# A change to a kernel

A Trainium2 kernel in raw Bass. Each change is traced through the code before it is run; then its result is given, and at the end why.

## The kernel

This version passes the check below. Parts that the changes do not touch are left out, as marked.

~~~python
from contextlib import ExitStack
import concourse.bass as bass
from concourse import mybir
F32 = mybir.dt.float32
F32R = mybir.dt.float32r
U32 = mybir.dt.uint32
ALU = mybir.AluOpType
ACT = mybir.ActivationFunctionType
AXX = mybir.AxisListType.X
P = 128
D = 128
HEADS = 4
# ... lines 13 to 16 left out
C = 32
Q = P // C
# ... lines 19 to 23 left out
def bc(ap, axis, n):
    v = ap.unsqueeze(axis)
    shape = list(v.shape)
    shape[axis] = n
    return v.to_broadcast(shape)
class Chain:
    def __init__(self, eng, sem):
        self.eng, self.sem, self.base, self.k = eng, sem, 0, 0
# ... lines 32 to 35 left out
    def link(self, ins):
        self.mark(ins)
        self.wait()
    def wait(self, k=None):
        self.eng.wait_ge(self.sem, self.base + (self.k if k is None else k))
    def enter(self, i, per):
        self.done, self.per, self.k = self.base + self.k, per, 0
        self.base = i * per + self.done
    def leave(self, n):
        assert self.k == self.per, f"{self.k} links in the body, {self.per} stated"
        self.base, self.k = self.done + n * self.per, 0
def hybrid_kernel(nc, ap, out, phases=4):
    assert phases == 4
    B, L, _ = ap["hidden"].shape
    NB = B * L // P
    BPB = L // P
    E, _, HID = ap["w_fc"].shape
    HC = HID // P
    GB = 4
    GT = GB * P
    NT = (2 * B * L - E) // GT + E
    CAP = B * L + GT
    SPARE = E * CAP
    ROW = D + 2 * E
    TO = D + E
    IR = 8
    WB = 4 * HID + 2 * E
    BF, BP, OH = 4 * HID, 4 * HID + HC, 4 * HID + E
    XB = 4
    GPB = BPB // GB
    assert GPB == 2 and B == 2 * Q and L == B * P
    CG = BPB // 2
    NCK = L // C
# ... lines 69 to 71 left out
    ctx = ExitStack()
    with ctx:
        delta_ctx = ExitStack()
        def sb(name, shape, dt=F32):
            return ctx.enter_context(nc.sbuf_tensor(name, [P] + shape, dt))
        def sb1(name, shape, dt=F32):
            return delta_ctx.enter_context(nc.sbuf_tensor(name, [P] + shape, dt))
        def sem(name):
            return ctx.enter_context(nc.semaphore(name))
        ps = ctx.enter_context(nc.psum_tensor("ps", [P, 8, 512], F32))
        x = sb("x", [NB, D])
# ... lines 83 to 86 left out
        neg_half = sb("neg_half", [NB])
        e_col = sb("e_col", [1])
        iota8 = sb("iota8", [E])
        ids = sb("ids", [NB])
        first = sb("first", [E])
# ... lines 92 to 108 stand in the diff
        router = sb("router", [P])
        routerT = sb("routerT", [E])
        bfc_rows = sb("bfc_rows", [P])
        bpr_rows = sb("bpr_rows", [P])
        cst = sb("cst", [E, 2 * E])
        before = sb("before", [P])
# ... lines 115 to 118 left out
        pool_unused = sb("pool_unused", [4])
        rstd = sb("rstd", [BPB])
        y = sb("y", [BPB, D])
        r_stats = sb("r_stats", [BPB, 6])
        r_mv = sb("r_mv", [BPB, 2])
# ... lines 124 to 133 stand in the diff
        idx = sb("idx", [BPB, 8], U32)
        idxf = sb("idxf", [BPB, 2])
        dlt = sb("dlt", [BPB])
        tnh = sb("tnh", [BPB])
        w12 = sb("w12", [2, BPB])
        oh = sb("oh", [2, BPB, E])
        ohw = sb("ohw", [2, BPB, E])
        hit = sb("hit", [BPB, E])
        tot = sb("tot", [E, BPB])
        run = sb("run", [2, E, BPB])
        pos = sb("pos", [E, BPB])
        at = sb("at", [2, BPB, E])
# ... lines 146 to 151 stand in the diff
        gs = sb1("gs", [4, BPB, HEADS * DV])
        th = sb1("th", [BPB, HEADS])
        beta = sb1("beta", [BPB, HEADS])
        nbeta = sb1("nbeta", [BPB, HEADS])
        sq = sb1("sq", [BPB, KQ])
        ss = sb1("ss", [BPB, 2 * HEADS])
        rn = sb1("rn", [BPB, 2 * HEADS])
        kn = sb1("kn", [3, BPB, KW])
        qn = sb1("qn", [BPB, KW])
        R = sb1("R", [2, BPB, HEADS, RH])
        kT = sb1("kT", [CG, P])
        qT = sb1("qT", [3, CG, P])
        kqm = sb1("kqm", [CG, 2, 2, P])
        gp = sb1("gp", [3, BPB, HEADS, C])
        n_c = sb1("n_c", [BPB, HEADS, C])
        n_p = sb1("n_p", [C, C])
        t_p = sb1("t_p", [C, C])
        prod_all = sb1("prod", [2 * SUB * SUB])
        prod = prod_all[:, :].rearrange("p (b m l) -> p b m l", b=2, m=SUB)
        prod2 = prod_all[:, :].rearrange("p (m l) -> p m l", m=SUB)
        t_c = sb1("t_c", [BPB, HEADS, C])
        u = sb1("u", [2, BPB, HEADS * DV])
        wk = sb1("wk", [2, 2, KW])
        wT = sb1("wT", [2, CG, P])
        vp = sb1("vp", [2, 2, HEADS * DV])
        S = sb1("S", [2, Q, 2 * DV])
        oq = sb1("oq", [2, 2, HEADS * DV])
        o = sb1("o", [2, BPB, HEADS * DV])
        osq = sb1("osq", [GB, P])
        ro = sb1("ro", [2, GB * HEADS])
        oT = sb1("oT", [GT])
        def flat(v):
            return v.rearrange("p s t -> p (s t)")
        def diagonal_blocks(t, i, what):
# ... lines 186 to 190 left out
            return bass.AP(tensor=t[:, :, :].tensor, offset=t[:, :, :].offset + start,
                           ap=[list(t[:, :, :].ap[0]), [SUB * C + SUB, 2]] + dims)
        delta_ctx.close()
        n_e = sb("n_e", [E])
        over = sb("over", [E, B * L // GT])
# ... lines 196 to 199 left out
        in_e = sb("in_e", [NT + 1, E])
        in_f = sb("in_f", [NT + 1, E])
        tab = sb("tab", [2, NT + 1])
        tab_u = sb("tab_u", [2, NT + 1], U32)
        end_u = sb("end_u", [E], U32)
        hidf = sb("hidf", [HC, GT])
        lin_ctx = ExitStack()
        lin = lin_ctx.enter_context(nc.sbuf_tensor("lin", [P, 4, L], F32))
        l_yT, l_r0, l_r1, l_x = (lin[:, k, :] for k in range(4))
        l_r = (l_r0, l_r1)
        seq = lin_ctx.enter_context(nc.sbuf_tensor("seq", [P, 6, B, 1 + P], F32))
        l_kv, l_u1, l_u2, l_k0, l_k1, l_dec = (seq[:, k] for k in range(6))
        l_k = (l_k0, l_k1)
        rs1 = lin_ctx.enter_context(nc.sbuf_tensor("rs1", [P, 2 * L], F32))
        lin_ctx.close()
        wb = sb("wb", [XB, WB], F32R)
        xt = sb("xt", [XB, GB, ROW])
        yTh = sb("yTh", [2, GT], F32R)
        yTl = sb("yTl", [2, GT], F32R)
        hidh = sb("hidh", [2, HC, GT], F32R)
        hidl = sb("hidl", [2, HC, GT], F32R)
        out_t = sb("out_t", [2, GT])
        orow = sb("orow", [2, GB, D])
        wsel = sb("wsel", [GB, 2, E])
        wts = sb("wts", [IR, GB, 2])
# ... lines 225 to 230 stand in the diff
        xs = nc.dram_tensor("xs", [SPARE + GT, ROW], F32, kind="Internal").ap()
        res = [nc.dram_tensor(f"res{m}", [2 * B * L, D], F32, kind="Internal").ap() for m in range(2)]
        SEMS = {}
        def s(name):
            if name not in SEMS:
                SEMS[name] = sem(name)
            return SEMS[name]
# ... lines 238 to 244 stand in the diff
        P_SQ, P_SS, P_POW, P_GATE, P_O, P_T, P_X = (28, 1), (29, 2), (30, 3), (31, 4), (33, 6), (34, 7), (36, 9)
        R_VAR, R_RSTD, R_Y, R_T, R_LG, R_CHOOSE, R_TANH, R_RANK, R_WEIGH, R_PLACE = 10, 11, 13, 15, 17, 18, 19, 19, 20, 21
        R_SEND = (24, 28, 32, 36)
        SLOTS = 42
        BK_O, BK_P, BK_B, BK_A = 4, 5, 6, 7
        def route_banks(g):
            return (BK_P,) * 4 if g < B else (0, 0, 1, 1)
# ... lines 252 to 268 stand in the diff
                for r in range(2):
                    for j in range(Q):
                        src = ap["hidden"][Q * r + j, g * P:(g + 1) * P, :].rearrange("(c t) d -> t c d", t=C)
                        sp.dma_start(x_g[rows_of(j), g, :, r, :], src).then_inc(s(f"x_in{g % 2}"), 16)
            load_group(0)
# ... lines 274 to 282 left out
            with nc.allow_non_contiguous_dma(reason="a few hundred 4-byte elements, once"):
                for dst, src in loads:
                    sp.dma_start(dst, src).then_inc(s("w_in"), 16)
            for g in range(1, B):
# ... lines 287 to 334 stand in the diff
                for b in range(m * B, (m + 1) * B):
# ... lines 336 to 343 stand in the diff
            moe_sync(1)
            results_sync(1)
            for b in range(B):
                sp.wait_ge(s("r_took"), B + b + 1)
                for r in range(2):
                    for j in range(Q):
                        dst = out[Q * r + j, b * P:(b + 1) * P, :].rearrange("(c t) d -> t c d", t=C)
                        sp.dma_start(dst, x_g[rows_of(j), b, :, r, :]).then_inc(s("stored"), 16)
            sp.wait_ge(s("stored"), 16 * B * B)
        @block.gpsimd
        def _(pool):
# ... lines 355 to 362 left out
            pool.affine_select(out=ident[:, :], in_=ident[:, :], compare_op=ALU.not_equal, fill=1.0,
                               base=0, pattern=[[-1, P]], channel_multiplier=1)
            t_diag = t_p[:, :, :]
            pool.affine_select(out=t_diag, in_=t_diag, compare_op=ALU.not_equal, fill=1.0,
                               base=0, pattern=[[1, C], [-1, C]], channel_multiplier=0)
            pool.iota(iota8[:, :], pattern=[[1, E]], base=0, channel_multiplier=0,
                      allow_small_or_imprecise_dtypes=True)
            pool.iota(first[:, :], pattern=[[CAP, E]], base=0, channel_multiplier=0,
                      allow_small_or_imprecise_dtypes=True)
            pool.iota(steps[:, :], pattern=[[GT, B * L // GT]], base=0, channel_multiplier=0,
# ... lines 373 to 387 stand in the diff
            ch.eng.sem_inc(s("fillers"), 1)
            for q in range(Q):
                r = slice(C * q, C * q + C)
                ins = pool.affine_select(out=m_p[r, :], in_=m_p[r, :], compare_op=ALU.is_ge, fill=0.0,
                                         base=0, pattern=[[1, C]], channel_multiplier=-1)
# ... lines 393 to 401 left out
            def stage_a(g, t):
                if t == A_NORM:
# ... lines 404 to 415 left out
            def send(g, n):
                pool.wait_ge(s("moe_slot"), g + 1)
                for k in range(2):
                    pool.indirect_dma_start(
                        xs[:, :], bass.IndirectOffsetOnAxis(slot_u[:, g % 2, k, n:n + 1], 0),
# ... lines 421 to 427 left out
            pool.wait_ge(s("w_in"), 16 * N_W)
# ... lines 429 to 434 left out
            pool.tensor_scalar(half_br[:, :], b_rkv[:, 0:1], 0.5, None, ALU.mult).then_inc(s("lam_ready"), 1)
# ... lines 436 to 446 left out
            def moe_pool(m):
                def sm(name):
                    return s(f"moe_{name}")
                for t in range(m * NT, (m + 1) * NT):
                    pool.wait_ge(sm("row"), t + 1)
                    for j in range(GB):
                        pool.indirect_dma_start(
                            res[m][:, :], bass.IndirectOffsetOnAxis(idt[:, t % IR, j:j + 1], 0),
                            orow[:, t % 2, j, :], None, bounds_check=2 * B * L - 1, oob_is_err=False).then_inc(sm(f"put{t % 2}"), 16)
# ... lines 456 to 474 left out
        def _(ve):
# ... lines 476 to 478 left out
            def variances(n0, nb, var_sem, y_sem, y_at, stats=stats, mv=mv, rstd=rstd, shift=shift):
                ve.wait_ge(s(y_sem), y_at)
                for j in range(nb):
                    ins = ve.bn_stats(stats[:, j, :], x[:, bass.ds(n0 + j, 1), :].rearrange("p a c -> p (a c)"))
# ... lines 483 to 490 left out
            def stage_l(g, t):
# ... lines 492 to 494 left out
                if g == 0 and t == L_T:
                    ve.wait_ge(s("w_in"), 16 * N_W)
# ... lines 497 to 499 left out
            def stage_a(g, t):
                for half in range(GPB):
                    hb = slice(half * GB, (half + 1) * GB)
                    if t == A_SS + 1 + half:
# ... lines 504 to 506 left out
                if t == A_SS + 3:
                    ch.wait(marks["ss"])
                    ve.tensor_scalar(ss[:, :, :], ss[:, :, :], NORM_MIN_SQ, None, ALU.max).then_inc(s("d_ss"), 1)
                for k, (dst, c0, h0) in enumerate(((kn[:, g % 3], 0, 0), (qn[:, :, :], KW, HEADS))):
                    if t == A_KN + k:
                        ve.wait_ge(s("d_rn"), g + 1)
# ... lines 513 to 531 stand in the diff
                if t in A_GRAM:
                    c = A_GRAM.index(t)
                    ve.wait_ge(s("d_gram"), g * CG + c + 1)
                    both = slice(2 * c, 2 * c + 2)
                    grams = ps[:, 0:4, 0:P].rearrange("p b (h z t) -> p b h z t", h=2, z=2)
                    ve.tensor_tensor(n_c[:, both].rearrange("p n (a h) t -> p (n a) h t", h=2), grams[:, :, :, 0],
                                     bc(nbeta[:, both].rearrange("p n (a h) -> p (n a) h", h=2), 3, C), ALU.mult)
                    ve.tensor_tensor(gp[:, g % 3, both].rearrange("p n (a h) t -> p (n a) h t", h=2), grams[:, :, :, 1],
                                     bc(bc(m_p[:, :], 1, 2), 1, 4), ALU.mult).then_inc(s("d_gp"), 1)
            def row_of_inverse(g, t, step):
# ... lines 542 to 545 left out
                if 1 <= i < C and step == 0:
# ... lines 547 to 550 left out
                    if i < SUB:
                        ins = ve.tensor_tensor(prod[:, :, 0:i, 0:i], diagonal_blocks(t_p, i, "ml"),
                                               bc(diagonal_blocks(n_p, i, "row"), 2, i), ALU.mult)
# ... lines 554 to 571 left out
            def stage_c(g, t):
                for c in range(CG):
# ... lines 574 to 578 left out
                    if k == C_V:
                        ve.wait_ge(s("d_ws"), at + 1)
                        ve.wait_ge(s("d_uw"), at + 1)
                        ve.tensor_tensor(by_pair(vp[:, at % 2]), by_pair(u[:, g % 2, both]), ps[:, 0:4, WS0:WS0 + 2 * DV],
                                         ALU.subtract).then_inc(s("d_vp"), 1)
# ... lines 584 to 596 left out
            def post(g, half, t):
# ... lines 598 to 608 left out
                if t == P_O[half]:
                    ch.wait(marks["gs"])
                    ve.wait_ge(s("d_ro"), g * GPB + half + 1)
                    ve.tensor_tensor(o4.rearrange("p n (h d) -> p (n h) d", d=DV),
                                     gs4.rearrange("p n (h d) -> p (n h) d", d=DV),
                                     bc(ro[:, half], 2, DV), ALU.mult).then_inc(s("d_og"), 1)
# ... lines 615 to 623 left out
            def choose(g):
# ... lines 625 to 632 left out
                ve.tensor_tensor(dlt[:, :], top[:, :, 1], top[:, :, 0], ALU.subtract).then_inc(s("moe_dlt"), 1)
                ch.wait(k)
                ch.link(ve.tensor_copy(idxf[:, :, :], idx[:, :, 0:2]))
                for k in range(2):
                    ins = ve.tensor_tensor(oh[:, k], bc(iota8[:, :], 1, BPB), bc(idxf[:, :, k], 2, E), ALU.is_equal)
                ch.link(ins)
                ve.tensor_tensor(hit[:, :, :], oh[:, 0], oh[:, 1], ALU.add).then_inc(s("moe_hit"), 1)
            def weigh(g):
# ... lines 641 to 645 left out
                for k in range(2):
                    ins = ve.tensor_tensor(ohw[:, k], oh[:, k], bc(w12[:, k, :], 2, E), ALU.mult)
                ch.link(ins)
                ch.mark(ve.tensor_tensor(ysc[:, g % 2, :, D:D + E], ohw[:, 0], ohw[:, 1], ALU.add))
                ch.mark(ve.scalar_tensor_tensor(ysc[:, g % 2, :, TO:TO + E], oh[:, 1], float(B * L),
                                                bc(ids[:, g % B * BPB:(g % B + 1) * BPB], 2, E), ALU.mult, ALU.add))
            def place(g):
# ... lines 653 to 655 left out
                base = first[:, :] if g % B == 0 else run[:, 1 - g % 2, :, BPB - 1]
                ch.link(ve.tensor_tensor(tot[:, :, 0], tot[:, :, 0], base, ALU.add))
# ... lines 658 to 660 left out
                ch.link(ve.tensor_tensor(pos[:, :, :], run[:, g % 2], total, ALU.subtract))
                ch.link(ve.tensor_tensor(pos[:, :, :], pos[:, :, :],
                                         ps[:, route_banks(g)[3], 0:BPB * E].rearrange("p (n e) -> p e n", n=BPB), ALU.add))
                ch.link(ve.tensor_tensor(at[:, :, :, :], oh[:, :, :, :],
                                         bc(pos[:, :, :].rearrange("p e n -> p n e"), 1, 2), ALU.mult))
                ch.link(ve.tensor_reduce(slot[:, :, :], at[:, :, :, :], AXX, ALU.add))
                if g >= 2:
                    ve.wait_ge(s(f"moe_sent{g % 2}"), 16 * 2 * BPB * (g // 2))
# ... lines 669 to 676 stand in the diff
                    choose(g)
                if t == R_WEIGH:
                    weigh(g)
# ... lines 680 to 690 stand in the diff
            for h in range(2):
                ch.link(ve.tensor_reduce(mcol[:, h, :], by_head[:, h], AXX, ALU.add))
                ve.tensor_reduce(head_of[:, h, 0:1], mcol[:, h, :], AXX, ALU.add).then_inc(s("masks"), 1)
            ve.memset(S[:, 0], 0.0).then_inc(s("d_S"), 1)
            for i in range(-3, B + 1):
# ... lines 696 to 715 left out
            def route_table(m):
                def sm(name):
                    return s(f"moe_{name}")
                def table():
                    last = run[:, 1 - B % 2, :, BPB - 1]
                    ve.tensor_copy(end_u[:, :], last).then_inc(sm("ends"), 1)
                    ch.link(ve.tensor_tensor(n_e[:, :], last, first[:, :], ALU.subtract))
                    ch.link(ve.tensor_tensor(over[:, :, :], bc(steps[:, :], 1, E), bc(n_e[:, :], 2, B * L // GT), ALU.is_lt))
                    ch.link(ve.tensor_reduce(t_e[:, :], over[:, :, :], AXX, ALU.add))
                    ch.link(ve.tensor_tensor_scan(t_end[:, :], ones_row[:, 0:E], t_e[:, :], 0.0, ALU.mult, ALU.add))
                    ch.link(ve.tensor_tensor(t_at[:, :], t_end[:, :], t_e[:, :], ALU.subtract))
                    ve.tensor_tensor(in_e[:, :, :], bc(tiles[:, :], 2, E), bc(t_at[:, :], 1, NT + 1), ALU.is_ge)
                    ve.tensor_tensor(in_f[:, :, :], bc(tiles[:, :], 2, E), bc(t_end[:, :], 1, NT + 1), ALU.is_ge)
                    ch.link(ve.scalar_tensor_tensor(row0[:, :], t_at[:, :], float(-GT), first[:, :], ALU.mult, ALU.add))
                    ch.link(ve.tensor_tensor(in_e[:, :, :], in_e[:, :, :], in_f[:, :, :], ALU.subtract))
                    ch.link(ve.tensor_tensor(in_f[:, :, :], in_e[:, :, :], bc(iota8[:, :], 1, NT + 1), ALU.mult))
                    ch.link(ve.tensor_reduce(tab[:, 1], in_f[:, :, :], AXX, ALU.add))
                    ch.link(ve.tensor_scalar(row0[:, :], row0[:, :], float(-SPARE), None, ALU.add))
                    ch.link(ve.scalar_tensor_tensor(in_f[:, :, :], bc(tiles[:, :], 2, E), float(GT), bc(row0[:, :], 1, NT + 1),
                                                    ALU.mult, ALU.add))
                    ch.link(ve.tensor_tensor(in_f[:, :, :], in_f[:, :, :], in_e[:, :, :], ALU.mult))
                    ch.link(ve.tensor_reduce(tab[:, 0], in_f[:, :, :], AXX, ALU.add))
                    ch.link(ve.tensor_scalar(tab[:, 0], tab[:, 0], float(SPARE), None, ALU.add))
                    ve.tensor_copy(tab_u[:, :, :], tab[:, :, :]).then_inc(sm("tab"), 1)
                table()
            def moe_vector(m):
                def sm(name):
                    return s(f"moe_{name}")
                def tokens_low(t):
                    ve.wait_ge(sm("yh"), t + 1)
                    if t >= 2:
                        ve.wait_ge(sm("fc"), (t - 1) * HC)
                    ve.tensor_tensor(yTl[:, t % 2, :], ps[:, 4, :], yTh[:, t % 2, :].bitcast(F32), ALU.subtract)\
                        .then_inc(sm("yl"), 1)
                def weights(t):
                    b = t % XB
                    ve.wait_ge(sm(f"w{b}"), 16 * (t // XB + 1))
                    ve.wait_ge(sm(f"x{b}"), 16 * (t // XB + 1))
                    if t >= IR:
                        ve.wait_ge(sm(f"put{t % 2}"), 16 * GB * puts(t - IR + 1, t % 2))
                    own = bc(bc(wb[:, b, OH:OH + E].bitcast(F32), 1, 2), 1, GB)
                    ch.link(ve.tensor_tensor(wsel[:, :, :, :], xt[:, b, :, D:ROW].rearrange("p j (z e) -> p j z e", z=2),
                                             own, ALU.mult))
                    ch.link(ve.tensor_reduce(wts[:, t % IR], wsel[:, :, :, :], AXX, ALU.add))
                    ve.tensor_copy(idt[:, t % IR, :], wts[:, t % IR, :, 1]).then_inc(sm("wts"), 1)
                def hidden_low(t, c):
                    ve.wait_ge(sm("hf"), t * HC + c + 1)
# ... lines 763 to 766 left out
                    ve.tensor_tensor(hidl[:, t % 2, c, :], hidf[:, c, :], hidh[:, t % 2, c, :].bitcast(F32), ALU.subtract)\
                        .then_inc(sm("lo"), 1)
                def rows(t):
# ... lines 770 to 772 left out
                    ve.tensor_tensor(orow[:, t % 2], ps[:, 6, :].rearrange("p (j c) -> p j c", j=GB),
                                     bc(wts[:, t % IR, :, 0], 2, D), ALU.mult).then_inc(sm("row"), 1)
                t0, t1 = m * NT, (m + 1) * NT
                weights(t0)
                tokens_low(t0)
                for t in range(t0, t1 + 2):
                    if t + 1 < t1:
                        weights(t + 1)
                        tokens_low(t + 1)
                    for c in range(HC):
                        if t < t1:
                            hidden_low(t, c)
                        if c == 1 and t >= t0 + 2:
                            rows(t - 2)
            ve.wait_ge(s("d_x"), GPB * B)
            route_table(0)
            moe_vector(0)
            def add_results(b):
                ve.wait_ge(s(f"r_in{b % 2}"), 16 * 2 * (b // 2 + 1))
                xb = x[:, b % B * BPB:(b % B + 1) * BPB, :]
                ch.link(ve.tensor_tensor(rs[b % 2][:, 0], rs[b % 2][:, 0], rs[b % 2][:, 1], ALU.add))
                ins = ve.tensor_tensor(xb, xb, rs[b % 2][:, 0], ALU.add)
                ins.then_inc(s("r_took"), 1)
                ve.wait_ge(s("r_took"), b + 1)
            def linrec_vector():
                def residual(b):
                    for half in range(GPB):
                        ve.wait_ge(s("l_out"), b * GPB + half + 1)
                        xg = x[:, bass.ds(b * BPB + half * GB, GB), :]
                        ve.tensor_tensor(xg, xg, ps[:, half, :].rearrange("p (n c) -> p n c", n=GB), ALU.add)\
                            .then_inc(s("l_x"), 1)
                def batch(b, p, first=False, last=False):
                    for half in range(GPB):
                        ve.wait_ge(s("l_k"), b * GPB + half + 1)
                        here = slice(Q * half, Q * half + Q)
                        ins = ve.scalar_tensor_tensor(l_kv[:, here, 1:1 + P],
                                                      ps[:, 4 + 3 * half, :].rearrange("p (q t) -> p q t", t=P),
                                                      b_rkv[:, 2:3], l_k[p][:, here, 1:1 + P], ALU.add, ALU.mult)
# ... lines 811 to 861 left out
            route_table(1)
            moe_vector(1)
            for b in range(B, 2 * B):
                add_results(b)
# ... lines 866 to 873 stand in the diff
                (bfc_rows[0:E * HC, :], ap["b_fc"].rearrange("e (c p) -> (e c) p", p=P)),
                (bpr_rows[0:E, :], ap["b_proj"]),
            ]
            with nc.allow_non_contiguous_dma(reason="a few hundred 4-byte elements, once"):
                for dst, src in loads:
                    act.dma_start(dst, src).then_inc(s("w_in"), 16)
# ... lines 880 to 883 left out
            def stage_l(g, t):
# ... lines 885 to 887 left out
                for r in range(2):
                    if t == L_T + r:
                        act.wait_ge(s("d_T"), g * GPB + r + 1)
                        tile = ps[:, BK_A, :].rearrange("p (c j t) -> p c j t", c=CG, j=Q)
                        if g + 1 < B:
                            if g >= 1:
                                act.wait_ge(s("d_conv"), (g - 1) * GPB + r + 1)
                            act.copy(yT[:, (g + 1) % 2, r, :, 0:3], tile[:, CG - 1, :, C - 3:C])
                        if g >= 2:
                            act.wait_ge(s("d_conv"), (g - 2) * GPB + r + 1)
                        act.copy(yT[:, g % 2, r, :, 3:3 + P].rearrange("p j (c t) -> p c j t", t=C), tile)\
# ... lines 899 to 904 left out
            def stage_a(g, t):
                n = t - A_PROJ
                if 0 <= n < BPB:
# ... lines 908 to 913 left out
                    act.copy(kqv[:, n, :], ps[:, bank, 0:G0])
                    act.activation(th[:, n, :], ps[:, bank, B0:NPROJ], ACT.Tanh, scale=0.5)
                    act.activation(gs[:, g % 4, n, :], ps[:, bank, G0:B0], ACT.Silu).then_inc(s("d_kqv"), 1)
                half = t - A_SQ
# ... lines 918 to 922 left out
                for z in range(2):
                    if t == A_KQT[z] + 1:
# ... lines 925 to 929 left out
                        if z == 0:
                            act.copy(kT[:, :, :], turned)
                        else:
                            if g >= 3:
                                act.wait_ge(s("d_o"), (g - 2) * CG)
                            act.copy(qT[:, g % 3], turned)
# ... lines 936 to 938 left out
            def applied(g, c):
# ... lines 940 to 945 left out
                act.copy(wk[:, c % 2].rearrange("p n (h d) -> p n h d", h=HEADS), uw[:, :, :, DV:RH])
                act.copy(u[:, g % 2, 2 * c:2 * c + 2].rearrange("p n (h d) -> p n h d", h=HEADS), uw[:, :, :, 0:DV])\
                    .then_inc(s("d_uw"), 1)
            def turned_w(g, c):
                act.wait_ge(s("d_wT"), g * CG + c + 1)
                act.copy(wT[:, g % 2, c, :], ps[:, BK_O, 0:P]).then_inc(s("d_wTs"), 1)
            def stage_c(g, t):
                for c in range(CG):
                    if t == C_AT[c] + C_V:
# ... lines 955 to 958 left out
                        act.copy(oq[:, at % 2].rearrange("p n (a d) -> p (n a) d", d=2 * DV), ps[:, 0:4, QS0:QS0 + 2 * DV])\
# ... lines 960 to 966 left out
            def post(g, half, t):
# ... lines 968 to 971 left out
                if t == P_T[half]:
                    act.wait_ge(s("d_oT"), g * GPB + half + 1)
                    act.copy(oT[:, :], ps[:, BK_P, :]).then_inc(s("d_oTs"), 1)
            def route_rows(g):
# ... lines 976 to 978 left out
                normalise(g % B * BPB, lambda j: ysc[:, g % 2, j, 0:D], r_rstd, r_shift, "moe_y")
            def route_turned(g):
                for half in range(GPB):
                    act.wait_ge(s("moe_yT"), g * GPB + half + 1)
                    act.copy(yTf[:, half * GT:(half + 1) * GT], ps[:, route_banks(g)[half], :]).then_inc(s("moe_yf"), 1)
# ... lines 984 to 986 left out
            def stage_r(g, t):
                if t == R_Y:
                    route_rows(g)
                if t == R_T:
                    route_turned(g)
# ... lines 992 to 1004 stand in the diff
                    if 0 <= i < B:
                        stage_c(i, t)
                    if 0 <= i - 1 < B:
                        post(i - 1, 1, t)
# ... lines 1009 to 1018 left out
                    if i == -3 and t == L_T + GPB:
                        act.wait_ge(s("setup_T"), 1)
                        act.copy(routerT[:, :], ps[:, 0, 0:E])
                        act.wait_ge(s("fillers"), 1)
                        act.copy(cst[:, :, 0:HC], ps[:, 0, 128:128 + E * HC].rearrange("p (e c) -> p e c", e=E))
                        act.copy(cst[:, :, HC], ps[:, 0, 256:256 + E]).then_inc(s("setup_sb"), 1)
            def moe_scalar(m):
                def sm(name):
                    return s(f"moe_{name}")
                def tokens_high(t):
                    act.wait_ge(sm("T"), t + 1)
                    if t >= 2:
                        act.wait_ge(sm("fc"), (t - 1) * HC)
                    act.copy(yTh[:, t % 2, :], ps[:, 4, :]).then_inc(sm("yh"), 1)
                def hidden(t, c):
                    act.wait_ge(sm("fc"), t * HC + c + 1)
                    if t >= 1:
                        act.wait_ge(sm("lo"), (t - 1) * HC + c + 1)
                    if c < 2 and t >= 2:
                        act.wait_ge(sm("dn"), t - 1)
                    b_col = wb[:, t % XB, BF + c:BF + c + 1].bitcast(F32)
# ... lines 1040 to 1043 left out
                def outputs(t):
# ... lines 1045 to 1047 left out
                    act.activation(out_t[:, t % 2, :], ps[:, 5, :], ACT.Identity, bias=wb[:, t % XB, BP:BP + 1].bitcast(F32))\
                        .then_inc(sm("oT"), 1)
                t0, t1 = m * NT, (m + 1) * NT
                tokens_high(t0)
                for t in range(t0, t1 + 1):
                    if t + 1 < t1:
                        tokens_high(t + 1)
                    for c in range(HC):
                        if t < t1:
# ... lines 1057 to 1062 stand in the diff
                    act.wait_ge(s("l_rstd"), b + 1)
                    normalise(b * BPB, lambda j: y[:, j, :], rstd, shift, "l_y")
                def turned(b):
                    for half in range(GPB):
                        act.wait_ge(s("l_T"), b * GPB + half + 1)
                        act.copy(l_yT[:, half * GT:(half + 1) * GT].rearrange("p (j c t) -> p c j t", j=Q, t=C),
                                 ps[:, 0, :].rearrange("p (c j t) -> p c j t", c=CG, t=C)).then_inc(s("l_yT"), 1)
                def gates(b):
                    p = b % 2
                    for half in range(GPB):
                        hs = slice(half * GT, half * GT + GT)
# ... lines 1074 to 1076 left out
                        act.activation(l_k[p][:, Q * half:Q * half + Q, 1:1 + P],
                                       ps[:, 3 + 3 * half, :].rearrange("p (q t) -> p q t", t=P),
                                       ACT.Exp, bias=b_rkv[:, 1:2]).then_inc(s("l_k"), 1)
# ... lines 1080 to 1108 left out
        def _(pe):
# ... lines 1110 to 1130 left out
            def stage_a(g, t):
                n = t - A_PROJ
# ... lines 1133 to 1143 left out
                for z in range(2):
                    if t == A_KQT[z]:
                        src = (kn[:, g % 3], qn[:, :, :])[z]
# ... lines 1147 to 1149 left out
                        for c in range(CG):
                            ins = pe.transpose(ps[:, BK_A, c * P:(c + 1) * P],
                                               src[:, 2 * c:2 * c + 2, :].rearrange("p n d -> p (n d)"), ident[:, :])
                        ins.then_inc(s("d_kqT"), 1)
                if t in A_GRAM:
                    c = A_GRAM.index(t)
# ... lines 1156 to 1191 left out
            def chunk(g, c, k):
                at = g * CG + c
                if k == 0:
# ... lines 1195 to 1198 left out
                    for left, col0 in ((wT[:, g % 2, c, :], WS0), (qT[:, g % 3, c, :], QS0)):
                        for j in range(Q):
                            for a in range(4):
                                ins = pe.matmul(ps[rows_of(j), a, col0:col0 + 2 * DV], left[rows_of(a), rows_of(j)],
# ... lines 1203 to 1228 left out
            def post(g, half, t):
# ... lines 1230 to 1236 left out
                if t == P_T[half] + 1:
                    pe.wait_ge(s("d_oTs"), g * GPB + half + 1)
                    for j in range(GB):
                        ins = pe.matmul(ps[:, BK_P, j * P:(j + 1) * P], oT[:, j * P:(j + 1) * P], wo[:, :],
                                        start=True, stop=True)
                    ins.then_inc(s("d_out"), 1)
            def route_turn(g):
                for half in range(GPB):
# ... lines 1245 to 1249 left out
                    for j in range(GB):
                        n = half * GB + j
                        pe.wait_ge(s("moe_y"), g * BPB + n + 1)
                        ins = pe.transpose(ps[:, route_banks(g)[half], j * P:(j + 1) * P], ysc[:, g % 2, n, 0:D], ident[:, :])
# ... lines 1254 to 1277 left out
            for i in range(-3, B + 1):
                for t in range(SLOTS):
# ... lines 1280 to 1293 left out
                    if i == -3 and t == L_T + GPB:
                        pe.wait_ge(s("w_in"), 16 * N_W)
                        pe.transpose(ps[:, 0, 0:E], router[0:E, :], ident[0:E, 0:E])
                        pe.transpose(ps[:, 0, 128:128 + E * HC], bfc_rows[0:E * HC, :], ident[0:E * HC, 0:E * HC])
# ... lines 1298 to 1300 left out
            def moe_tensor(m):
                def sm(name):
                    return s(f"moe_{name}")
                def turn(t):
                    pe.wait_ge(sm(f"x{t % XB}"), 16 * (t // XB + 1))
                    if t >= 1:
                        pe.wait_ge(sm("yl"), t)
                    for j in range(GB):
                        ins = pe.transpose(ps[:, 4, j * P:(j + 1) * P], xt[:, t % XB, j, 0:D], ident[:, :])
                    ins.then_inc(sm("T"), 1)
                def up(t):
                    b = t % XB
                    pe.wait_ge(sm(f"w{b}"), 16 * (t // XB + 1))
                    pe.wait_ge(sm("yl"), t + 1)
                    for c in range(HC):
                        if t >= 1:
                            pe.wait_ge(sm("hf"), (t - 1) * HC + c + 1)
                        high = wb[:, b, c * P:(c + 1) * P]
                        low = wb[:, b, HID + c * P:HID + (c + 1) * P]
# ... lines 1320 to 1322 left out
                def down(t):
                    b = t % XB
                    if t >= 1:
                        pe.wait_ge(sm("oT"), t)
                    for c in range(HC):
                        pe.wait_ge(sm("lo"), t * HC + c + 1)
                        high = wb[:, b, 2 * HID + c * P:2 * HID + (c + 1) * P]
                        low = wb[:, b, 3 * HID + c * P:3 * HID + (c + 1) * P]
                        pe.matmul(ps[:, 5, :], high, hidh[:, t % 2, c, :], start=(c == 0), stop=False)
                        pe.matmul(ps[:, 5, :], high, hidl[:, t % 2, c, :], start=False, stop=False)
                        ins = pe.matmul(ps[:, 5, :], low, hidh[:, t % 2, c, :], start=False, stop=(c == HC - 1))
                    ins.then_inc(sm("dn"), 1)
                def back(t):
                    pe.wait_ge(sm("oT"), t + 1)
# ... lines 1337 to 1341 left out
                t0, t1 = m * NT, (m + 1) * NT
                turn(t0)
                for t in range(t0, t1 + 2):
# ... lines 1345 to 1348 left out
                    if t >= t0 + 2:
                        back(t - 2)
                    if t0 < t <= t1:
                        down(t - 1)
            moe_tensor(0)
            def linrec_tensor():
                def front(b):
# ... lines 1356 to 1365 left out
                    for half in range(GPB):
# ... lines 1367 to 1369 left out
                        for t in (1, 0, 2):
                            ins = pe.matmul(ps[:, 2 + 3 * half + t, :], w_rkv[:, t * D:(t + 1) * D],
                                            l_yT[:, half * GT:(half + 1) * GT], start=True, stop=True)
                        ins.then_inc(s("l_rkv"), 1)
                def project(b, ahead):
                    pe.wait_ge(s("l_xT"), b + 2)
                    for half in range(GPB):
                        if ahead and half == 0:
                            pe.wait_ge(s("l_yT"), (b + 2) * GPB)
                        for j in range(GB):
                            n = half * GB + j
                            cols = slice(j * D, (j + 1) * D)
# ... lines 1382 to 1387 stand in the diff
                    if b >= 1:
                        route_turn(B + b - 1)
                        route_logits(B + b - 1)
                    if b + 1 < B:
# ... lines 1392 to 1401 left out
_NAMES = {
    "hidden": "L0_attn_a_hidden_states", "conv_w": "L0_attn_a_conv_w", "Wq": "L0_attn_a_Wq",
    "Wk": "L0_attn_a_Wk", "Wv": "L0_attn_a_Wv", "Wb": "L0_attn_a_Wb", "Wg": "L0_attn_a_Wg",
    "norm_w": "L0_attn_a_norm_w", "Wo": "L0_attn_a_Wo", "W_rkv": "L0_attn_b_W_rkv",
    "b_rkv": "L0_attn_b_b_rkv", "W_o": "L0_attn_b_W_o", "b_o": "L0_attn_b_b_o",
# ... lines 1407 to 1410 left out
def kernel(**inputs):
# ... lines 1412 to 1416 left out
    for short, name in _NAMES.items():
        a = np.ascontiguousarray(inputs[name])
        arrays[f"in_{short}"] = a
        aps[short] = nc.dram_tensor(f"in_{short}", a.shape, F32, kind="ExternalInput").ap()
    out = nc.dram_tensor("out_x", inputs[_NAMES["hidden"]].shape, F32, kind="ExternalOutput").ap()
# ... lines 1422 to 1424 left out
~~~

## The check

Each version is built for the chip and then run in the instruction-level simulator with its race detector on. The run must end, and the outputs must be finite and agree with the reference within bounds. A version can fail by a data race, a semaphore race, a deadlock, NaN or inf, wrong values, a read of memory that it has not written, or a refusal by the build. The simulator fills memory that was never written with NaN and refuses most reads of bytes that still belong to an earlier tile. The race detector takes semaphore waits and drains, with what follows from them, as order. Queue order serves between TensorE's matmuls and transposes, except in the row-tile case below; on another engine it does not order a compute instruction's write after an earlier compute instruction's read, whatever the distance. It also counts as data races, when nothing orders them, two engines on one PSUM bank and 32-partition quadrant, reads included; two matmuls from different row tiles of one tiling mode into one bank and quadrant; and two Pool instructions in which different Q7 cores both read or both write the same 16 partitions, the cores being counted from each operand's start partition. A wait on an engine's compute instruction covers its earlier compute instructions. Most reads of SBUF or PSUM bytes last written under another tensor's name are refused, padding included.

## Change 1, to the kernel above

~~~diff
--- before.py
+++ after.py
@@ -92,17 +92,14 @@
         restart = sb("restart", [E, BPB])
         steps = sb("steps", [B * L // GT])
         tiles = sb("tiles", [NT + 1])
-        filler = sb("filler", [GB, ROW])
+        filler = sb("filler", [ROW])
         ones_row = sb("ones_row", [P])
         conv_w = sb("conv_w", [4])
         w_all = sb("w_all", [NPROJ])
         wo = sb("wo", [D])
         norm_col = sb("norm_col", [1])
         tap = sb("tap", [4, P])
-        w_rkv = sb("w_rkv", [3 * D])
         b_rkv = sb("b_rkv", [3])
-        w_o = sb("w_o", [D])
-        bo_row = sb("bo_row", [D])
         nu_col = sb("nu_col", [1])
         ga_col = sb("ga_col", [1])
         lam = sb("lam", [4])
@@ -124,10 +121,6 @@
         r_rstd = sb("r_rstd", [BPB])
         shift = sb("shift", [BPB])
         r_shift = sb("r_shift", [BPB])
-        prep_ctx = ExitStack()
-        raw = prep_ctx.enter_context(nc.sbuf_tensor("raw", [P, 2, HID], F32))
-        hl = prep_ctx.enter_context(nc.sbuf_tensor("hl", [P, 2, HID], F32R))
-        prep_ctx.close()
         yTf = sb("yTf", [L])
         lg = sb("lg", [BPB, E])
         top = sb("top", [BPB, 8])
@@ -146,6 +139,8 @@
         slot = sb("slot", [2, BPB])
         slot_u = sb("slot_u", [2, 2, BPB], U32)
         ysc = sb("ysc", [2, BPB, ROW])
+        raw = sb1("raw", [HID])
+        hl = sb1("hl", [2, HID], F32R)
         yT = sb1("yT", [2, 2, Q, 3 + P])
         hS = sb1("hS", [CG, 2, Q, C])
         kqv = sb1("kqv", [BPB, G0])
@@ -225,6 +220,9 @@
         idt = sb("idt", [IR, GB], U32)
         rs = (hidf[:, :, :].rearrange("p c g -> p (c g)"), rs1[:, :])
         rs = tuple(v.rearrange("p (z n d) -> p z n d", z=2, d=D) for v in rs)
+        w_rkv = sb("w_rkv", [3 * D])
+        w_o = sb("w_o", [D])
+        bo_row = sb("bo_row", [D])
         l_const = sb("l_const", [2])
         carry = sb("carry", [B])
         wblob = nc.dram_tensor("wblob", [E, P, WB], F32, kind="Internal").ap()
@@ -238,7 +236,7 @@
         block = ctx.enter_context(nc.Block())
         x_g = x[:, :, :].rearrange("p (g c r) d -> p g c r d", c=CG, r=2)
         L_VAR, L_RSTD, L_Y, L_T, L_CONV, L_H = 1, 2, 4, 9, (30, 34), (33, 37)
-        A_PROJ, A_SQ, A_SS, A_NORM, A_KN, A_R, A_KQT, A_GRAM = 0, 9, 10, 13, 20, 22, (26, 28), (33, 35, 37, 39)
+        A_PROJ, A_SQ, A_SS, A_NORM, A_KN, A_RV, A_RK, A_KQT, A_GRAM = 0, 9, 10, 13, 20, 23, 25, (26, 28), (33, 35, 37, 39)
         B_INV, B_TC = 1, 32
         UW, WT = ((34, 37), (9, 13)), ((36, 39), (11, 15))
         C_AT, C_V, C_KV, C_S, C_PV, C_O = (0, 10, 20, 30), 1, 2, 3, 2, 5
@@ -252,17 +250,20 @@
         WS0, QS0, KV0 = 0, 2 * DV, 0
         def rows_of(k):
             return slice(C * k, C * k + C)
-        N_W = 20
+        N_W = 17
         N_PREP = 2 * E
+        PREP = (16, 38)
+        def prep_piece(i, t):
+            return 2 * (i + 2) + PREP.index(t) if t in PREP and 0 <= i + 2 < E else None
         def puts(t, p):
             return (t + 1 - p) // 2
         def prep_in(sp, k):
             e, kind = divmod(k, 2)
-            if k >= 2:
-                sp.wait_ge(s("p_lo"), k - 1)
+            if k >= 1:
+                sp.wait_ge(s("p_lo"), k)
             src = ap["w_proj"][e].rearrange("(c p) n -> p c n", p=P) if kind else ap["w_fc"][e]
-            dst = raw[:, k % 2, :].rearrange("p (c n) -> p c n", c=HC) if kind else raw[:, k % 2, :]
-            sp.dma_start(dst, src).then_inc(s(f"p_in{k % 2}"), 16)
+            dst = raw[:, :].rearrange("p (c n) -> p c n", c=HC) if kind else raw[:, :]
+            sp.dma_start(dst, src).then_inc(s("p_in"), 16)
         @block.sync
         def _(sp):
             def load_group(g):
@@ -287,48 +288,56 @@
                 sp.wait_ge(s(f"x_in{(g - 1) % 2}"), 16 * B * ((g - 1) // 2 + 1))
                 load_group(g)
             prep_in(sp, 0)
-            prep_in(sp, 1)
             for k in range(N_PREP):
                 e, kind = divmod(k, 2)
                 sp.wait_ge(s("p_lo"), k + 1)
                 sp.dma_start(wblob[e, :, kind * 2 * HID:(kind + 1) * 2 * HID],
                              hl[:, :, :].rearrange("p z f -> p (z f)").bitcast(F32)).then_inc(s("p_out"), 16)
-                if k + 2 < N_PREP:
-                    prep_in(sp, k + 2)
+                if k + 1 < N_PREP:
+                    prep_in(sp, k + 1)
             sp.wait_ge(s("setup_sb"), 1)
             with nc.allow_non_contiguous_dma(reason="64 bytes a partition and expert, once"):
                 sp.dma_start(wblob.rearrange("e p w -> p e w")[:, :, 4 * HID:WB], cst[:, :, :]).then_inc(s("p_cst"), 16)
             sp.wait_ge(s("fillers"), 1)
-            sp.dma_start(xs[SPARE:SPARE + GT, :].rearrange("(p j) c -> p j c", j=GB), filler[:, :, :]).then_inc(s("spare"), 16)
+            sp.dma_start(xs[SPARE:SPARE + GT, :].rearrange("(p j) c -> p j c", j=GB), bc(filler[:, :], 1, GB)).then_inc(s("spare"), 16)
             def moe_sync(m):
                 def sm(name):
                     return s(f"moe_{name}")
                 sp.wait_ge(sm("ends"), m + 1)
                 for e in range(E):
                     end = sp.value_load(end_u[0:1, e:e + 1], min_val=0, max_val=SPARE - GT)
-                    sp.dma_start(xs[bass.ds(end, GT), :].rearrange("(p j) c -> p j c", j=GB), filler[:, :, :])\
+                    sp.dma_start(xs[bass.ds(end, GT), :].rearrange("(p j) c -> p j c", j=GB), bc(filler[:, :], 1, GB))\
                         .then_inc(sm("filled"), 16)
+                if m == 0:
+                    sp.wait_ge(s("p_out"), 16 * N_PREP)
+                    sp.wait_ge(s("p_cst"), 16)
+                def weights(t):
+                    b, k = t % XB, t - m * NT
+                    e = sp.value_load(tab_u[0:1, 1, k:k + 1], min_val=0, max_val=E - 1)
+                    if t >= XB:
+                        sp.wait_ge(sm("wts"), t - XB + 1)
+                        sp.wait_ge(sm("oT"), t - XB + 1)
+                    sp.dma_start(wb[:, b, :].bitcast(F32), wblob[bass.ds(e, 1)].rearrange("a p w -> p (a w)"))\
+                        .then_inc(sm(f"w{b}"), 16)
+                t0, ahead = m * NT, 2
+                sp.wait_ge(sm("tab"), m + 1)
+                for t in range(t0, t0 + ahead):
+                    weights(t)
                 sp.wait_ge(sm("filled"), 16 * E * (m + 1))
                 for p in range(2):
                     sp.wait_ge(sm(f"sent{p}"), 16 * 2 * BPB * (B // 2) * (m + 1))
                 if m == 0:
-                    sp.wait_ge(s("p_out"), 16 * N_PREP)
-                    sp.wait_ge(s("p_cst"), 16)
                     sp.wait_ge(s("spare"), 16)
-                sp.wait_ge(sm("tab"), m + 1)
-                for t in range(m * NT, (m + 1) * NT):
-                    b, k = t % XB, t - m * NT
+                for t in range(t0, t0 + NT):
+                    b, k = t % XB, t - t0
                     row = sp.value_load(tab_u[0:1, 0, k:k + 1], min_val=0, max_val=SPARE)
-                    e = sp.value_load(tab_u[0:1, 1, k:k + 1], min_val=0, max_val=E - 1)
                     if t >= XB:
                         sp.wait_ge(sm("T"), t - XB + 1)
                         sp.wait_ge(sm("wts"), t - XB + 1)
                     sp.dma_start(xt[:, b], xs[bass.ds(row, GT), :].rearrange("(p j) c -> p j c", j=GB))\
                         .then_inc(sm(f"x{b}"), 16)
-                    if t >= XB:
-                        sp.wait_ge(sm("oT"), t - XB + 1)
-                    sp.dma_start(wb[:, b, :].bitcast(F32), wblob[bass.ds(e, 1)].rearrange("a p w -> p (a w)"))\
-                        .then_inc(sm(f"w{b}"), 16)
+                    if t >= t0 + ahead:
+                        weights(t)
             def results_sync(m):
                 for p in range(2):
                     sp.wait_ge(s(f"moe_put{p}"), 16 * GB * puts((m + 1) * NT, p))
@@ -336,8 +345,8 @@
                     if b >= 2:
                         sp.wait_ge(s("r_took"), b - 1)
                     for k in range(2):
-                        r0 = k * B * L + b % B * L
-                        sp.dma_start(rs[b % 2][:, k], res[m][r0:r0 + L, :].rearrange("(n p) c -> p n c", p=P))\
+                        by_row = res[m][k * B * L:(k + 1) * B * L, :].rearrange("(p n) c -> p n c", p=P)
+                        sp.dma_start(rs[b % 2][:, k], by_row[:, b % B * BPB:(b % B + 1) * BPB, :])\
                             .then_inc(s(f"r_in{b % 2}"), 16)
             moe_sync(0)
             results_sync(0)
@@ -373,15 +382,15 @@
                       allow_small_or_imprecise_dtypes=True)
             pool.iota(tiles[:, :], pattern=[[1, NT + 1]], base=0, channel_multiplier=0,
                       allow_small_or_imprecise_dtypes=True)
-            pool.iota(ids[:, :], pattern=[[P, NB]], base=0, channel_multiplier=1, allow_small_or_imprecise_dtypes=True)
+            pool.iota(ids[:, :], pattern=[[1, NB]], base=0, channel_multiplier=NB, allow_small_or_imprecise_dtypes=True)
             pool.memset(before[:, :], 1.0)
             pool.memset(restart[:, :, :], 1.0)
             pool.memset(cst[:, :, :], 0.0)
-            ch.link(pool.memset(filler[:, :, :], 0.0))
+            ch.link(pool.memset(filler[:, :], 0.0))
             pool.affine_select(out=before[:, :], in_=before[:, :], compare_op=ALU.is_ge, fill=0.0,
                                base=-1, pattern=[[1, P]], channel_multiplier=-1)
             pool.memset(restart[:, :, 0:1], 0.0)
-            pool.iota(filler[:, :, TO:TO + E], pattern=[[0, GB], [0, E]], base=2 * B * L, channel_multiplier=0,
+            pool.iota(filler[:, TO:TO + E], pattern=[[0, E]], base=2 * B * L, channel_multiplier=0,
                       allow_small_or_imprecise_dtypes=True)
             ch.link(pool.affine_select(out=cst[:, :, E:2 * E], in_=cst[:, :, E:2 * E], compare_op=ALU.not_equal, fill=1.0,
                                        base=0, pattern=[[1, E], [-1, E]], channel_multiplier=0))
@@ -513,19 +522,19 @@
                         ve.tensor_tensor(dst.rearrange("p n (h d) -> p n h d", d=DK),
                                          kqv[:, :, c0:c0 + KW].rearrange("p n (h d) -> p n h d", d=DK),
                                          bc(rn[:, :, h0:h0 + HEADS], 3, DK), ALU.mult).then_inc(s("d_kn"), 1)
-                if t == A_R:
+                if t == A_RV:
                     ve.tensor_scalar(beta[:, :, :], th[:, :, :], 0.5, 0.5, ALU.mult, ALU.add)
                     marks["beta"] = ch.mark(ve.tensor_scalar(nbeta[:, :, :], th[:, :, :], -0.5, -0.5, ALU.mult, ALU.add))
                 for half in range(GPB):
                     hb = slice(half * GB, (half + 1) * GB)
-                    if t == A_R + 1 + half:
+                    if t == A_RV + half:
                         ch.wait(marks["beta"])
                         if g >= 2:
                             ve.wait_ge(s("d_uwp"), (g - 1) * CG)
                         ve.tensor_tensor(R[:, g % 2, hb, :, 0:DV],
                                          kqv[:, hb, V0:V0 + HEADS * DV].rearrange("p n (h d) -> p n h d", d=DV),
                                          bc(beta[:, hb, :], 3, DV), ALU.mult)
-                if t == A_R + 3:
+                if t == A_RK:
                     ve.wait_ge(s("d_kn"), 2 * g + 1)
                     ve.tensor_tensor(R[:, g % 2, :, :, DV:RH], kn[:, g % 3].rearrange("p n (h d) -> p n h d", d=DK),
                                      bc(beta[:, :, :], 3, DK), ALU.mult).then_inc(s("d_R"), 1)
@@ -669,8 +678,6 @@
                 ve.tensor_copy(slot_u[:, g % 2], slot[:, :, :]).then_inc(s("moe_slot"), 1)
             def stage_r(g, t):
                 if t == R_VAR:
-                    if g == 0:
-                        ve.wait_ge(s("p_out"), 16 * N_PREP)
                     ve.wait_ge(s("d_x"), (g + 1) * GPB)
                     route_variances(g)
                 if t == R_CHOOSE:
@@ -680,11 +687,10 @@
                 if t == R_PLACE:
                     place(g)
             def prep_low(i, t):
-                k, left = divmod(t - 2, 5)
-                if i in (-2, -1) and left == 0 and 0 <= k < E:
-                    k += (i + 2) * E
+                k = prep_piece(i, t)
+                if k is not None:
                     ve.wait_ge(s("p_hi"), k + 1)
-                    ve.tensor_tensor(hl[:, 1, :], raw[:, k % 2, :], hl[:, 0, :].bitcast(F32), ALU.subtract)\
+                    ve.tensor_tensor(hl[:, 1, :], raw[:, :], hl[:, 0, :].bitcast(F32), ALU.subtract)\
                         .then_inc(s("p_lo"), 1)
             ve.wait_ge(s("consts"), 1)
             by_head = ident[:, :].rearrange("p (a h d) -> p h a d", h=2, d=DK)
@@ -866,8 +872,7 @@
         @block.scalar
         def _(act):
             loads = [
-                (w_rkv[:, :], ap["W_rkv"]), (b_rkv[:, :], ap["b_rkv"].rearrange("(t p) -> p t", p=P)),
-                (w_o[:, :], ap["W_o"]), (bo_row[0:1, :], ap["b_o"].rearrange("(a n) -> a n", a=1)),
+                (b_rkv[:, :], ap["b_rkv"].rearrange("(t p) -> p t", p=P)),
                 (nu_col[:, :], ap["nu_log"].rearrange("(p a) -> p a", a=1)),
                 (ga_col[:, :], ap["gamma_log"].rearrange("(p a) -> p a", a=1)),
                 (router[0:E, :], ap["router_w"]),
@@ -992,13 +997,12 @@
                 if t == R_TANH:
                     route_tanh(g)
             def prep_high(i, t):
-                k, left = divmod(t - 2, 5)
-                if i in (-2, -1) and left == 0 and 0 <= k < E:
-                    k += (i + 2) * E
-                    act.wait_ge(s(f"p_in{k % 2}"), 16 * (k // 2 + 1))
+                k = prep_piece(i, t)
+                if k is not None:
+                    act.wait_ge(s("p_in"), 16 * (k + 1))
                     if k >= 1:
                         act.wait_ge(s("p_out"), 16 * k)
-                    act.copy(hl[:, 0, :], raw[:, k % 2, :]).then_inc(s("p_hi"), 1)
+                    act.copy(hl[:, 0, :], raw[:, :]).then_inc(s("p_hi"), 1)
             for i in range(-3, B + 1):
                 for t in range(SLOTS):
                     prep_high(i, t)
@@ -1057,6 +1061,10 @@
                             hidden(t, c)
                     if t > t0:
                         outputs(t - 1)
+            act.wait_ge(s("moe_tab"), 1)
+            for dst, src in ((w_rkv[:, :], ap["W_rkv"]), (w_o[:, :], ap["W_o"]),
+                             (bo_row[0:1, :], ap["b_o"].rearrange("(a n) -> a n", a=1))):
+                act.dma_start(dst, src).then_inc(s("l_w"), 16)
             moe_scalar(0)
             def linrec_scalar():
                 def rows(b):
@@ -1382,6 +1390,7 @@
                             pe.matmul(ps[:, half, cols], ones_row[0:1, :], bo_row[0:1, :], start=True, stop=False)
                             ins = pe.matmul(ps[:, half, cols], l_x[:, n * P:(n + 1) * P], w_o[:, :], start=False, stop=True)
                         ins.then_inc(s("l_out"), 1)
+                pe.wait_ge(s("l_w"), 16 * 3)
                 pe.sem_inc(s("l_x"), GPB)
                 front(0)
                 for b in range(B):
~~~

### Trace

1. Hunks in order.
- filler shrinks to [ROW]; w_rkv, w_o, bo_row leave the permanent region.
- prep_ctx with raw and hl goes; raw [HID] and hl [2, HID] become the first two `sb1` tensors, before yT.
- w_rkv, w_o, bo_row are allocated after idt and rs.
- A_R splits into A_RV = 23 and A_RK = 25.
- N_W goes 20 to 17; PREP slots and `prep_piece` are new; `prep_in` uses one raw buffer and one semaphore p_in.
- SP: prep loop, broadcast filler DMAs, weight loads hoisted two tiles ahead, p_out and p_cst waits moved, results read by `by_row`.
- Pool: ids pattern and filler set-up.
- Vector: beta and R slots; the p_out wait at R_VAR goes; prep_low follows `prep_piece`.
- Scalar: three set-up loads removed, prep_high re-slotted, three loads counted on l_w after moe_tab.
- TensorE: waits l_w for 48.

2. Shapes. `GPB == 2` with GB = 4 gives BPB = 8, L = 1024, B = 8, Q = 4, NB = 64. hidf viewed as z=2, n=8, d=128 gives HC = 4, HID = 512. Taking E = 8 (the 8-wide top): ROW = 144, WB = 2064, NT = 31 + 8 = 39, N_PREP = 16.

3. Does everything fit? Permanent bytes fall by 1728 (filler) + 1536 + 512 + 512 = 4288. The delta region grows by 2048 + 4096 = 6144, so the peak grows by 1856 bytes. With DK = 16, DV = 32, SUB = 16 the delta tensors sum to about 147,600 bytes and the printed permanent ones to about 64,000, about 211,600 together. The Trainium skill's SBUF page gives roughly 208 KiB (212,992) usable. Several allocations are left out, so the total cannot be formed exactly. This stays a risk, not a finding.

4. Filler. `bc(filler[:, :], 1, GB)` is [P, 4, 144] with step 0 on a source, against xs viewed [P, 4, 144]. The DMA page allows a repeating source. Pool memsets it, links, then writes `filler[:, TO:TO + E]` before fillers is raised. Closed.

5. Token ids. New id is 64*p + n: for p = 0, n = 0 it is 0; for p = 127, n = 63 it is 8191. The second choice adds B*L = 8192. `by_row` reads row k*8192 + 64*p + n, and the group slice takes n = 8b..8b+7, matching x's block index. Filler id 16384 exceeds bounds_check 16383. Closed.

6. Prep handshake. k = 0: p_in 16, Scalar writes hl[0], p_hi 1, Vector writes hl[1], p_lo 1, SP stores hl (p_out 16) and issues load k = 1. At k = 1 Scalar waits p_in 32 and p_out 16 before rewriting hl[0]. At k = 15 (i = 5, t = 38) it waits p_in 256 and p_out 240. One load and one store at most are in flight per semaphore, since the next load follows p_lo, hence the prior p_in wait, and the next store follows p_lo too, hence Scalar's prior p_out wait. No deadlock: `for i in range(-3, B + 1)` covers i = -2..5. Closed.

7. Who waits for the last store, k = 15? Scalar's largest p_out wait is 16*15 = 240. Vector's `ve.wait_ge(s("p_out"), 16 * N_PREP)` is removed. The printed remaining wait for 256 is SP's, in moe_sync(0), after `sp.wait_ge(sm("ends"), m + 1)`.

8. Which later tensors share hl's bytes? From the delta base, raw is 0..2047 and hl 2048..6143. After `delta_ctx.close()` the reused space holds n_e (32), over (8*16*4 = 512), the small ones on lines 196-199 (t_e, t_end, t_at and row0 are used later, about 128 together), in_e (40*8*4 = 1280, ending near 1952), in_f (1280, ending near 3232), tab and tab_u (320 each), end_u (32), hidf (8192). So in_f, tab, tab_u and end_u fall inside hl, and hidf begins inside it. Rounding shifts these by a few bytes, not out of a 4 KiB range.

9. Are those writes ordered after the k = 15 store's read of hl? hidf is written by Scalar after xt loads, which SP issues after the p_out 256 wait, so that one closes. end_u is not like it: Vector runs `ve.wait_ge(s("d_x"), GPB * B)`, then `ve.tensor_copy(end_u[:, :], last).then_inc(sm("ends"), 1)`. SP reaches its p_out wait only after that very increment. in_f and tab follow on Vector with `ch.link` waits on Vector itself.

10. Could d_x carry the order indirectly? d_x belongs to the attention path. The only p_out values seen by an engine feeding it are up to 240 (Scalar). The store needs p_lo 16, which orders it after Vector's hl write, not before Vector's later write. SP's subsequent increments (spare, p_cst) are waited only by SP in printed lines. The Trainium skill's DMA page says the ordering a kernel author has is the completion semaphore, and that the same queue or engine is not a substitute for waiting on it. Time distance (i = 5 to the end) is not an order. Some loop lines (696-715 on Vector) are left out; nothing printed suggests a second p_out wait there. The store's read of hl and Vector's write of end_u (then in_f, tab) are unordered.

11. raw against n_e, over, in_e: raw's load is waited by Scalar (p_in 256), Scalar's read by Vector (p_hi 16), and Vector's own read is covered by its later chain waits. Closed; only hl is exposed.

12. A_RV. At t = 23 beta is marked, then waited, then R's V half 0; half 1 at t = 24; K part at 25 as before (A_R + 3 = 25). d_uwp is waited at the same slots. Closed.

13. Hoisted weights. For m = 0, t = 0 and 1, wb is filled after tab ≥ 1 and p_out and p_cst; wblob is complete. For m = 1, t = 39 and 40, waits are wts and oT ≥ 36 and 37, and tab ≥ 2 follows the routing that consumes linrec's output, so lin's overlaid bytes are done. In the loop t = 2 onward keeps the same waits. No cycle: oT(t-4) never needs weights(t).

14. w_rkv and friends. They sit about 104,000 bytes past the delta base, beyond lin, seq and rs1 (49,344 bytes from a base near 12,100), so linrec does not overwrite them. They overlay late delta tensors, with the load after moe_tab ≥ 1, which follows d_x 16. TensorE waits l_w 48 = 3*16 before front(0). N_W 17 matches three loads removed. Closed.

15. Weighing. The build's space limit is close but not shown broken. The printed code shows a DMA read of hl that nothing orders before Vector's write to end_u, lost when the p_out wait went while hl moved into reused space. That holds on every schedule for an order-based detector. The forecast is a data race on hl's bytes between the last prep store and route_table(0), with a space refusal as the lesser possibility.

Verdict before the run: it fails with a data race (chance of passing: 13 in 100).

### Result

The version failed with a data race.

~~~text
RaceCondition: Single-core race (core 0)
WRITE(end_u) without proper synchronization with prior op READ(hl) that updates p_out to 256, but this WRITE only waited on p_out >= 240. The prior op is SDMA packets on HWDGE queue of SP (qSPDynamicHW) engines 0,1,2,3,4,5,6,7,8,9,10,11,12,13,14,15 (#106 on engine 0).
Prior Instruction I-196 :  SP DMACopy wait:S[p_lo]>=16 out=[dt.float32@wblob_set+1850368:[[2064, 128], [1, 1024]]] in=[dt.float32@hl_set:[[1024, 128], [1, 1024]]] queue=qSPDynamicHW mode=Copy oob_is_err=True cce_op=AluOpType.bypass single_packet=False ant_dge_precooked=True  update:S[p_out]+=16
Current Instruction I-7761 : DVE TensorCopy wait:S[d_x]>=16 out=[dt.uint32@end_u_set:[[8, 128], [1, 8]]] in=[dt.float32@run_set+71:[[128, 128], [8, 8]]]  update:S[moe_ends]++1
~~~

## Trying a fix

Steps 7 to 10 found this fault. The message's 256 is the k = 15 store's `p_out`, its 240 Scalar's last wait, and `WRITE(end_u)` Vector's first copy in `route_table(0)`. Vector can itself wait for 256 there; that also covers `in_f`, `tab` and `tab_u`.

~~~diff
--- before.py
+++ after.py
@@ -792,4 +792,5 @@
                             rows(t - 2)
             ve.wait_ge(s("d_x"), GPB * B)
+            ve.wait_ge(s("p_out"), 16 * N_PREP)
             route_table(0)
             moe_vector(0)
~~~

The new wait stands before every Vector write of `route_table(0)`, so all 16 stores have read `hl`. It cannot close a cycle: SP issues the last store on `p_lo` 16, before it needs `ends`. No bytes are added and no count changes. What the stopped run never reached remains the risk: the hoisted weight loads, `by_row` and the late `w_rkv` load, all of which look ordered. A pass is likely. Chance of passing: 86 in 100.

The patched version passed the check.

The patched version passed, so the added wait cures the fault in the simulator's run and the rest of the change stands beside it; it was not run on a chip. The wait gives up only the freedom of `route_table(0)` to start before the last prep store has completed. No printed line shows another place to mend. The hoisted weight loads, `by_row` and the late `w_rkv` load were not tested alone.

## Why change 1 failed

Before the change, Vector's `ve.wait_ge(s("p_out"), 16 * N_PREP)` at `R_VAR` guarded the reuse of the prep buffers, long before `route_table(0)`.

The deciding rule is in the message, and the Trainium skill's DMA page agrees: only the full completion count shows that a DMA has finished. A chip has no such order either. An overtaken store would put wrong weights in `wblob`, but the store is issued long before the copy, so actual harm is unclear (not run).

The trace in hindsight. The forecast of the trace was right, by the right cause; steps 7 to 10 decided it and hold. The message's offset 1850368 = 7*128*2064 + 1024 confirms the E = 8 that step 2 assumed and the HID = 512 that it derived. Step 3's doubt over space is settled, since the build went through. Step 10 rested partly on left-out Vector lines; the message settles that no wait for 256 stood in them ahead of the copy. Step 8 placed `end_u` using a guessed size for left-out tensors, and the message confirms the overlap. The clean closings of steps 4 to 6 and 11 to 14 agree with the pass of the patched version.

To carry over. When a buffer moves into a region that is handed out again, or a completion wait is removed, check that every DMA that reads or writes that buffer, the last one included, is known to be complete, through a wait or a chain of waits, ahead of the first write by each new owner of the bytes.
